# A change to a kernel

A Trainium2 kernel in raw Bass. Each change is traced through the code before it is run; then its result is given, and at the end why.

## The inputs

From the reference program:

~~~python
kernel_name = 'mk_vit_tower_cls_d1_tok_img512_r4_f68a9a'
~~~

The reference program's inputs, by name, type and shape:

~~~text
x: float32 [8, 32, 32, 29]
cls_tok: float32 [1, 1, 128]
L0_tok_W: float32 [29, 128]
L0_attn_qkv_w: float32 [384, 128]
L0_attn_qkv_b: float32 [384]
L0_attn_out_w: float32 [128, 128]
L0_attn_out_b: float32 [128]
L0_ffn_ln1_g: float32 [128]
L0_ffn_ln1_b: float32 [128]
L0_ffn_wq: float32 [128, 128]
L0_ffn_wk: float32 [128, 128]
L0_ffn_wv: float32 [128, 128]
L0_ffn_wo: float32 [128, 128]
L0_ffn_ln2_g: float32 [128]
L0_ffn_ln2_b: float32 [128]
L0_ffn_wr: float32 [128, 64]
L0_ffn_w1: float32 [64, 128, 512]
L0_ffn_b1: float32 [64, 512]
L0_ffn_w2: float32 [64, 512, 128]
L0_ffn_b2: float32 [64, 128]
~~~

## The kernel

This version passes the check below. Parts that the changes do not touch are left out, as marked.

~~~python
from contextlib import ExitStack
import numpy as np
import concourse.bass as bass
from concourse import mybir
ALU = mybir.AluOpType
ACT = mybir.ActivationFunctionType
AX_X = mybir.AxisListType.X
F32 = mybir.dt.float32
F32R = mybir.dt.float32r
BF16 = mybir.dt.bfloat16
I32 = mybir.dt.int32
U32 = mybir.dt.uint32
P = 128
D = 128
H = 8
C = D // H
B = 8
S = 1024
NC = S // P
NT = NC + 1
F_IN = 29
E = 64
F = 512
FC = F // P
TOPK = 2
CAP = 2 * (B * (S + 1) * TOPK // E)
SLOTS = E * CAP
SC = CAP // P
EPS = 1e-5
SCALE = 1.0 / C ** 0.5
def later(n):
    return not (isinstance(n, int) and n == 0)
OUT_OF_BOUNDS = float(1 << 20)
HALF = 64
# ... lines 35 to 51 stand in the diff
    names = []
    if prev:
# ... lines 54 to 60 stand in the diff
    order.sort(key=lambda o: (o[0], o[1], rank.get(o[2], 0)))
    return [o[2] for o in order]
PROLOGUE = list(EMBED + PREPARE) + ["tm0", "tm1"]
FIRST = turns(0, False, True)
# ... lines 65 to 67 left out
class Slot:
    def __init__(self, pair, k, prev=True, nxt=True):
        self.start = False
        self.pair, self.k, self.prev, self.nxt = pair, k, prev, nxt
        self.n = 4 * pair + k
        self.names = CYCLE[k] if prev and nxt else LAST if prev else FIRST
        before = sum(len(c) for c in CYCLE)
# ... lines 75 to 85 left out
        self.pair, self.k = (0, -1) if n < 0 else (B // 2, 0)
        self.prev, self.nxt = n >= 0, n < 0
def build(nc, x, cls_tok, pe, tokW, wq1, wk1, wv1, bq1, bk1, bv1, wo1, bo1,
          ln1g, ln1b, wq2, wk2, wv2, wo2, ln2g, ln2b, wr, w1, b1, w2, b2,
          ident_d, headmask_d, headmaskT_d, lower_d, iota_d, valid_d, out):
    ctx = ExitStack()
    with ctx:
        def sb(name, shape, dt=F32):
            return ctx.enter_context(nc.sbuf_tensor(name, shape, dt))
        def psum(name, shape):
            return ctx.enter_context(nc.psum_tensor(name, shape, F32))
        def sem(name):
            return ctx.enter_context(nc.semaphore(name))
# ... lines 99 to 129 left out
        hb = sb("hb", [P, 2, NT, D])
        G = sb("G", [P, 2, NT, D])
        N = sb("N", [P, NT, D])
        st = sb("st", [P, NT, 6])
        sm = sb("sm", [P, 8, NT])
# ... lines 135 to 143 left out
        vcb = sb("vcb", [P, 2, D])
        qkc = sb("qkc", [P, 2])
        bd = sb("bd", [P, 2, H])
        bdp = sb("bdp", [P, 2, 2, H], F32R)
        mxu = sb("mxu", [P, 2, H, NC, 3])
        mr = sb("mr", [P, H, NC], F32R)
        mT = sb("mT", [NC, 2, P], F32R)
        pck = sb("pck", [P, H, NC])
# ... lines 152 to 159 stand in the diff
        pc = sb("pc", [H, S])
        pcs = sb("pcs", [P, P])
        pcT = sb("pcT", [P, NC, 32])
        cm = sb("cm", [P, D])
        cmv = sb("cmv", [H, D])
        crd = sb("crd", [P, 1])
        x2 = sb("x2", [P, NT, D])
# ... lines 167 to 169 left out
        e1 = sb("e1", [P, TOPK, NT])
        oh = sb("oh", [P, TOPK, NT, E])
        ohs = sb("ohs", [P, NT, E], BF16)
# ... lines 173 to 177 left out
        sidx = sb("sidx", [P, NT, TOPK], U32)
# ... lines 179 to 191 left out
        consts = sb("consts", [P, 5, NT])
# ... lines 193 to 200 left out
        xhc = psX[:, 0:NC * H]
        xrow = psX[0:1, 0:D]
        xm = psX[0:NC, 0:P]
# ... lines 204 to 214 stand in the diff
        T_ATT = H * NC
        UNITS = 2 * T_ATT
        TAKEN_0 = 1024
# ... lines 218 to 220 left out
        def slots(eng, slot):
            slot(Slot(0, 0, prev=False))
# ... lines 223 to 228 left out
        def chain(eng, name, links, count):
            seen = [0]
            def link(ins):
                seen[0] += 1
                assert seen[0] <= links
                ins.then_inc(s[name], 1)
                eng.wait_ge(s[name], links * count + seen[0])
            return link
        block = ctx.enter_context(nc.Block())
        @block.sync
        def _(sp):
# ... lines 240 to 248 left out
            for dst, src in loads:
                sp.dma_start(dst, src).then_inc(s["const"], 16)
# ... lines 251 to 259 left out
            def stack(p, z=None):
                for p0 in (GRP, HALF + GRP):
                    sp.dma_start(qst[p0:p0 + 1, p, :].bitcast(F32), zrow[:, :]).then_inc(s["stk%d" % p], 16)
                if z is not None:
                    sp.wait_ge(s["xfree"], z.turn("k1") + 1)
# ... lines 265 to 355 left out
        def _(pe_):
            pe_.wait_ge(s["const"], 16 * CONSTS)
            pe_.wait_ge(s["init"], 3)
            def turn(z, name):
                v = z.turn(name)
                if later(v):
                    pe_.wait_ge(s["xfree"], v)
# ... lines 363 to 399 left out
            def prepare(z, name):
# ... lines 401 to 403 left out
                if name in ("e0", "e1"):
                    i = int(name[1])
                    if i == 0:
                        pe_.wait_ge(s["x"], 16 * (2 * (z.pair + 1 if z.k == 3 else z.pair) + w + 1))
                    for c in range(4):
                        mm = pe_.matmul(x4[:, c, :], xT[:, (4 * i + c) * P:(4 * i + c + 1) * P], tokw[:, :],
# ... lines 410 to 419 stand in the diff
                    mm = pe_.matmul(psX[:, 1:2], wk[:, a, :], nT[:, 0, 0:1], start=True, stop=True)
                elif name in ("q0", "q1", "k0", "k1"):
                    i = int(name[1])
# ... lines 423 to 425 left out
                elif name == "ck":
                    pe_.wait_ge(s["bd"], j + 1)
# ... lines 428 to 449 left out
                elif name == "pt":
                    pe_.wait_ge(s["pcs"], 16 * (j + 1))
# ... lines 452 to 457 left out
                elif name == "cf":
                    pe_.wait_ge(s["cmk"], j + 1)
# ... lines 460 to 462 left out
            def finish(z, name):
                a, w = (z.k - 1) % 4 // 2, (z.k - 1) % 2
                turn(z, name)
                if name in ("ct0", "ct1"):
                    i = int(name[2])
                    pe_.wait_ge(s["ctx"], H * z.n)
# ... lines 469 to 478 left out
            def route(z, name):
                b = 2 * z.pair if z.k == 3 else 2 * z.pair - 1
                turn(z, name)
                if name in ("xa", "xb"):
                    if name == "xa":
                        pe_.wait_ge(s["x2"], b + 1)
# ... lines 485 to 493 left out
                elif name in ("posa", "posb"):
                    if name == "posa":
                        pe_.wait_ge(s["oh"], b + 1)
# ... lines 497 to 501 left out
            def pe_slot(z):
                n = z.n
                w = z.k % 2
                for h in range(H):
                    for c in range(NC):
# ... lines 507 to 517 left out
                        elif z.prev:
                            values(z.n - 1, 1 - w, H - 1, NC - 1)
                        if c == 1 and h + 2 < H:
                            turn_maxima(z, n, h + 2, "tm%d" % (h + 2))
                        elif c == 1 and z.nxt:
# ... lines 523 to 538 stand in the diff
                prepare(z, name)
            pe_.wait_ge(s["minus"], 16 * H)
            for h in range(3):
                for c in range(NC):
# ... lines 543 to 547 left out
            z = Outside(2 * B)
# ... lines 549 to 555 left out
            pe_.sem_inc(s["hp"], 2 * FC)
            pe_.sem_inc(s["tp"], 2)
            pe_.sem_inc(s["yp"], 2)
# ... lines 559 to 592 left out
                down(2 * g, g, 0)
            down(E - 1, E // 2 - 1, 1)
        @block.scalar
        def _(act):
# ... lines 597 to 608 stand in the diff
                    act.wait_ge(s["mrow%d" % (h % 2)], 16 * (n * (H // 2) + h // 2))
                act.activation(mT[:, h % 2, :], xm, ACT.Copy).then_inc(s["xfree"], 1)
            def take_values(n, h):
                act.wait_ge(s["av"], n * T_ATT + NC * (h + 1))
                act.activation(avs[:, h % 2, :], psV[:, 0:256], ACT.Copy).then_inc(s["avs"], 1)
# ... lines 614 to 622 stand in the diff
                    act.activation(csc[:, 4:5], csc[:, 0:1], ACT.Exp, bias=csc[:, 2:3], scale=SCALE)
                    act.activation(pc[:, :], pc[:, :], ACT.Exp, bias=csc[:, 2:3], scale=SCALE,
                                   accum_out=csc[:, 3:4]).then_inc(s["ce"], 1)
                    return
                act.wait_ge(s["xfull"], z.turn(name) + 1)
                if name in ("nt0", "nt1", "ntc"):
                    if name == "ntc":
                        dst, src = nT[:, 0, 0:1], xcol
                    else:
                        i = int(name[2])
                        dst, src = nT[:, 1 + 4 * i:5 + 4 * i, :].rearrange("p c s -> p (c s)"), psX[:, :]
                    if a == 0:
                        ins = act.activation(dst, src, ACT.Copy)
                    else:
                        ins = act.activation(dst, src, ACT.Identity, bias=c1[:, 0:1], scale=g1[:, 0:1])
                    ins.then_inc(s["xfree"], 1)
                elif name in ("q0", "q1", "k0", "k1"):
# ... lines 640 to 643 left out
                    dst, bias = (qh, bq) if name[0] == "q" else (kh, bk)
                    act.activation(dst[:, 512 * i:512 * i + 512], psX[:, :], ACT.Identity,
                                   bias=bias[:, 0:1] if a == 0 else 0.0).then_inc(s["hi"], 1)
                elif name in ("v0", "v1"):
                    i = int(name[1])
                    act.activation(vt[:, w, 4 * i:4 * i + 4, :, 0:C], x4.rearrange("p c (h e) -> p c h e", h=H),
                                   ACT.Copy).then_inc(s["xfree"], 1)
                elif name == "vc":
                    act.activation(vcb[:, w, :], psX[:, 0:D], ACT.Copy).then_inc(s["xfree"], 1)
                elif name in ("cq0", "cq1"):
                    i = int(name[2])
                    act.activation(pc[:, 512 * i:512 * i + 512], psX[0:H, :], ACT.Copy).then_inc(s["xfree"], 1)
                elif name == "cf":
# ... lines 657 to 667 stand in the diff
                               bias=bv[:, 0:1] if (z.k - 1) % 4 // 2 == 0 else 0.0).then_inc(s["xfree"], 1)
            def route(z, name):
                b = 2 * z.pair if z.k == 3 else 2 * z.pair - 1
                if name == "rexp":
                    act.wait_ge(s["gd"], b + 1)
                    act.activation(rt[:, 1, :], rt[:, 0, :], ACT.Exp).then_inc(s["ge"], 1)
                    return
                dst, src = {"xa": (ctxT[:, 1:5, :], x4), "xb": (ctxT[:, 5:9, :], x4), "xc": (ctxT[:, 0, :], psX[:, 0:P]),
                            "lga": (lg[:, 1:NT, :], psX[:, :].rearrange("p (c e) -> p c e", e=E)),
                            "lgb": (lg[:, 0, :], psX[:, 0:E]),
                            "posa": (pos[:, 1:NT, :], psX[:, :].rearrange("p (c e) -> p c e", e=E)),
# ... lines 679 to 685 stand in the diff
                for h in range(H):
                    for c in range(NC):
                        t = NC * h + c
                        for i in range(2):
                            act.wait_ge(s["p2"], UNITS * n + 2 * t + i + 1)
                            if i == 0 and (t >= 4 or z.prev):
                                act.wait_ge(s["av"], n * T_ATT + t - 3)
                            act.activation(pr[:, t % 4, 512 * i:512 * i + 512], ps[:, (2 * t + i) % 3, :], ACT.Exp,
                                           scale=SCALE).then_inc(s["exp"], 1)
                        if c == 3 and h + 2 < H:
                            class_exp(n, h + 2)
                        elif c == 3 and z.nxt:
                            class_exp(z.n + 1, h + 2 - H)
                        if c == 0 and h >= 1:
                            take_values(n, h - 1)
                        elif c == 0 and z.prev:
                            take_values(z.n - 1, H - 1)
                        if c == 1 and h + 2 < H:
# ... lines 704 to 717 stand in the diff
                prepare(z, name)
            for h in range(2):
                turn_maxima(z, 0, h, "tm%d" % h)
                class_exp(0, h)
            slots(act, act_slot)
            z = Outside(2 * B)
            take_values(z.n - 1, H - 1)
            for name in ("ct0", "ct1"):
# ... lines 726 to 728 left out
            act.sem_inc(s["gl"], FC)
            with act.Fori(0, E // 2) as g:
                for i in range(2):
                    e = 2 * g + i
                    act.wait_ge(s["yp"], e + 1)
                    for f in range(FC):
                        act.wait_ge(s["hp"], FC * (e + 2) + f + 1)
                        act.activation(hid[i][:, f, :], ps[:, f, :],
                                       ACT.Gelu_apprx_tanh, bias=b1t[:, f, bass.ds(e, 1)]).then_inc(s["gl"], 1)
        @block.vector
        def _(dve):
            dve.sem_inc(s["p1u"], TAKEN_0)
# ... lines 741 to 764 left out
            def class_key(n, w, h):
                dve.wait_ge(s["mr"], n * H + h + 1)
                dve.tensor_tensor(pck[:, h, :], mxu[:, w, h, :, 2], mr[:, h, :].bitcast(F32),
                                  ALU.subtract).then_inc(s["pd"], 1)
            def split_values(z, n, w, h, name):
# ... lines 770 to 803 stand in the diff
                    dve.tensor_reduce(csc[:, 1:2], pc[:, 0:512], AX_X, ALU.max)
                    return
                if name == "cmaxb":
                    dve.wait_ge(s["xfree"], z.turn("cq1") + 1)
                    link(dve.tensor_reduce(csc[:, 8:9], pc[:, 512:S], AX_X, ALU.max))
                    link(dve.tensor_tensor(csc[:, 9:10], csc[:, 1:2], csc[:, 0:1], ALU.max))
                    link(dve.tensor_tensor(csc[:, 5:6], csc[:, 9:10], csc[:, 8:9], ALU.max))
                    dve.tensor_scalar(csc[:, 2:3], csc[:, 5:6], -SCALE, None, ALU.mult).then_inc(s["cm"], 1)
                    return
                dve.wait_ge(s["xfull"], z.turn(name) + 1)
                if name in ("e0", "e1"):
                    i = int(name[1])
                    if i == 0:
                        if later(z.pair) or z.k == 3:
                            dve.wait_ge(s["res"], 2 * z.pair + 1 if z.k == 3 else 2 * z.pair)
                        dve.tensor_copy(hb[:, w, 0, :], clst[:, :])
                    dve.tensor_tensor(hb[:, w, 1 + 4 * i:5 + 4 * i, :], x4, pe_t[:, 4 * i:4 * i + 4, :],
                                      ALU.add).then_inc(s["xfree"], 1)
                elif name == "qc":
                    dve.tensor_scalar(qkc[:, 0:1], psX[:, 0:1], bq[:, 0:1] if a == 0 else 0.0, None, ALU.add)
                    ins = dve.tensor_scalar(qkc[:, 1:2], psX[:, 1:2], bk[:, 0:1] if a == 0 else 0.0, None, ALU.add)
                    ins.then_inc(s["xfree"], 1)
                    dve.wait_ge(s["xfree"], z.turn(name) + 1)
                    dve.tensor_scalar(bd[:, 0, :], headmask[:, :], qkc[:, 0:1], None, ALU.mult)
                    link(dve.tensor_scalar(bd[:, 1, :], headmask[:, :], qkc[:, 1:2], None, ALU.mult))
                    link(dve.tensor_copy(bdp[:, :, 0, :], bd[:, :, :]))
                    dve.tensor_tensor(bdp[:, :, 1, :], bd[:, :, :], bdp[:, :, 0, :].bitcast(F32),
                                      ALU.subtract).then_inc(s["bd"], 1)
                elif name in ("q0", "q1", "k0", "k1"):
# ... lines 833 to 839 stand in the diff
                    dve.tensor_reduce(mxu[:, w, :, :, 2], psX[:, 0:2 * NC * H].rearrange(
                        "p (c i h) -> p h c i", i=2, h=H), AX_X, ALU.add).then_inc(s["xfree"], 1)
                elif name == "cc":
                    dve.tensor_copy(csc[:, 0:1], psX[0:H, 0:1]).then_inc(s["xfree"], 1)
                elif name == "pt":
                    dve.tensor_copy(pcT[:, :, 0:H], xhc.rearrange("p (h c) -> p c h", c=NC)).then_inc(s["xfree"], 1)
                    link(dve.tensor_tensor(csc[:, 6:7], csc[:, 3:4], csc[:, 4:5], ALU.add))
                    dve.scalar_tensor_tensor(cmv[:, :], vcb[0:H, w, :], csc[:, 4:5], headmaskT[0:H, :], ALU.mult,
                                             ALU.mult)
                    link(dve.reciprocal(csc[:, 7:8], csc[:, 6:7]))
                    for q in range(4):
                        dve.tensor_copy(crd[32 * q:32 * q + H, :], csc[:, 7:8])
                elif name == "co":
                    dve.tensor_tensor(cm[:, :], psX[:, 0:D], headmaskT[:, :], ALU.mult).then_inc(s["xfree"], 1)
                    dve.sem_inc(s["cmk"], 1)
            def finish(z, name):
                a, w = (z.k - 1) % 4 // 2, (z.k - 1) % 2
                t = (hb if a == 0 else G)[:, w]
# ... lines 858 to 869 stand in the diff
                    ins = dve.tensor_tensor(t[:, cs, :], x4, t[:, cs, :], ALU.add)
                ins.then_inc(s["xfree"], 1)
            def route(z, name, link):
                b = 2 * z.pair if z.k == 3 else 2 * z.pair - 1
                if name == "rmaxa":
                    dve.wait_ge(s["xfree"], z.turn("lgb") + 1)
# ... lines 876 to 878 left out
                elif name == "rmaxb":
                    for c in range(4, NT):
                        ins = dve.max(mv[:, c, :], lg[:, c, :])
                    link(ins)
                    dve.tensor_tensor(rt[:, 0, :], mv[:, :, 1], mv[:, :, 0], ALU.subtract).then_inc(s["gd"], 1)
# ... lines 884 to 886 left out
                elif name == "ridxb":
                    for c in range(4, NT):
                        ins = dve.max_index(mi[:, c, :], mv[:, c, :], lg[:, c, :])
                    link(ins)
                    for k in range(TOPK):
                        ins = dve.scalar_tensor_tensor(e1[:, k, :], mi[:, :, k], 1.0, valid[:, :], ALU.add, ALU.mult)
                    link(ins)
                elif name in ("roha", "rohb"):
                    k = "ab".index(name[3])
                    ins = dve.tensor_tensor(oh[:, k, :, :], iota1[:, :].unsqueeze(1).broadcast_to([P, NT, E]),
                                            e1[:, k, :].unsqueeze(2).broadcast_to([P, NT, E]), ALU.is_equal)
                    if k == 1:
                        ins.then_inc(s["ohr"], 1)
                elif name == "rred":
                    dve.wait_ge(s["ohp"], b + 1)
                    link(dve.tensor_reduce(pk[:, :, :], oh[:, :, :, :], AX_X, ALU.add))
                elif name == "routa":
                    link(dve.tensor_scalar(keep[:, :, :], pk[:, :, :], float(CAP), None, ALU.is_lt))
                    for k in range(TOPK):
# ... lines 906 to 908 left out
                        ins = dve.tensor_scalar(rt[:, 6 + k, :], pk[:, k, :], float(CAP - 1), None, ALU.min)
                    link(ins)
                    for k in range(TOPK):
                        dve.tensor_scalar(rt[:, 8 + k, :], rt[:, 2 + k, :], -OUT_OF_BOUNDS, OUT_OF_BOUNDS - CAP,
                                          ALU.mult, ALU.add)
                        ins = dve.scalar_tensor_tensor(rt[:, 10 + k, :], e1[:, k, :], float(CAP), rt[:, 6 + k, :],
                                                       ALU.mult, ALU.add)
                    link(ins)
                elif name == "routb":
                    dve.wait_ge(s["x2f"], b + 1)
                    for k in range(TOPK):
                        dve.tensor_tensor(sidx[:, :, k], rt[:, 4 + k, :], rt[:, 8 + k, :], ALU.add)
                        ins = dve.tensor_scalar(gidx[:, bass.ds(b, 1), :, k].rearrange("p o c -> p (o c)"),
                                                rt[:, 10 + k, :], -float(CAP), 0.0, ALU.add, ALU.max)
                    ins.then_inc(s["sidx"], 1)
                elif name == "routc":
                    dve.wait_ge(s["ge"], b + 1)
                    link(dve.tensor_scalar(rt[:, 2, :], rt[:, 1, :], 1.0, None, ALU.add))
                    link(dve.reciprocal(rt[:, 3, :], rt[:, 2, :]))
                    dve.wait_ge(s["sidx"], b + 1)
                    link(dve.tensor_tensor(rt[:, 4, :], rt[:, 3, :], rt[:, 1, :], ALU.mult))
                    for k in range(TOPK):
# ... lines 931 to 937 stand in the diff
                w = z.k % 2
                qlink = chain(dve, "qclink", QC_LINKS, z.n + 1)
                rlink = chain(dve, "rlink", R_LINKS, 2 * z.pair if z.k == 3 else 2 * z.pair - 1)
                for h in range(H):
                    for c in range(NC):
# ... lines 943 to 945 left out
                        elif z.nxt:
# ... lines 947 to 949 left out
                        elif c == 0 and z.nxt:
                            row_maxima(z.n + 1, 1 - w, h + 2 - H)
                        if c == 1 and h + 2 < H:
                            class_key(n, w, h + 2)
                        elif c == 1 and z.nxt:
                            class_key(z.n + 1, 1 - w, h + 2 - H)
# ... lines 956 to 979 stand in the diff
                        elif z.nxt:
# ... lines 981 to 987 stand in the diff
                    for i in range(2):
                        maxima(0, 0, h, c, i)
                if h < 2:
                    row_maxima(0, 0, h)
                    class_key(0, 0, h)
# ... lines 993 to 999 stand in the diff
            dve.wait_ge(s["ln"], 2 * z.n)
            for c in range(NT):
                ins = dve.tensor_scalar(x2[:, c, :], G[:, 1, c, :], sm[:, 4, c:c + 1], sm[:, 3, c:c + 1], ALU.mult,
                                        ALU.add)
            ins.then_inc(s["x2g"], 1)
            dve.wait_ge(s["x2g"], B)
            dve.tensor_tensor(x2[:, :, :], x2[:, :, :], g2[:, :].unsqueeze(1).broadcast_to([P, NT, D]),
                              ALU.mult).then_inc(s["x2g"], 1)
            dve.wait_ge(s["x2g"], B + 1)
            dve.tensor_tensor(x2[:, :, :], x2[:, :, :], c2[:, :].unsqueeze(1).broadcast_to([P, NT, D]),
                              ALU.add).then_inc(s["x2"], 1)
            rlink = chain(dve, "rlink", R_LINKS, B - 1)
            for name in DVE_ROUTE:
                route(z, name, rlink)
            dve.wait_ge(s["gated"], B)
            dve.sem_inc(s["attended"], 1)
            dve.sem_inc(s["yo"], 2)
            dve.sem_inc(s["xt"], 1)
            dve.sem_inc(s["ws"], 2)
            def take_slots(e, g, i):
# ... lines 1020 to 1023 left out
                dve.tensor_tensor(xl[i], psX[:, :], xh[i].bitcast(F32), ALU.subtract).then_inc(s["xt"], 1)
# ... lines 1025 to 1027 left out
                dve.tensor_tensor(w1l[i], w1t[i], w1h[i].bitcast(F32), ALU.subtract).then_inc(s["ws"], 1)
            def take_down(e, g, i):
# ... lines 1030 to 1032 left out
                dve.tensor_tensor(yout[i], ps[:, 4 + i, :].rearrange("p (c d) -> p c d", d=D),
                                  b2t[i].unsqueeze(1).broadcast_to([P, SC, D]), ALU.add).then_inc(s["yo"], 1)
# ... lines 1035 to 1043 left out
            dve.sem_inc(s["fin"], 2)
            dve.wait_ge(s["yst0"], 16 * (E // 2))
            dve.wait_ge(s["yst1"], 16 * (E // 2))
            with dve.Fori(0, B // 4) as g:
# ... lines 1048 to 1053 left out
                for m in range(4):
# ... lines 1055 to 1058 left out
                    for c in range(NT):
                        ins = dve.scalar_tensor_tensor(fin[m][:, c, :], rows[2 * i][:, c, :], gg[:, m, c, 0:1],
                                                       fin[m][:, c, :], ALU.mult, ALU.add)
                    ins.then_inc(s["done"], 1)
                    dve.wait_ge(s["done"], b + 1)
                    for c in range(NT):
                        ins = dve.scalar_tensor_tensor(fin[m][:, c, :], rows[2 * i + 1][:, c, :], gg[:, m, c, 1:2],
                                                       fin[m][:, c, :], ALU.mult, ALU.add)
                    ins.then_inc(s["fin"], 1)
        @block.gpsimd
        def _(pool):
# ... lines 1070 to 1073 left out
            pool.sem_inc(s["x2f"], 1)
            pool.sem_inc(s["ysf"], 2)
            last_slot = pool.to_reg(SLOTS - 1)
            for i, value in enumerate((-0.5, 0.5, 1.0 / D, EPS, -1.0)):
                pool.memset(consts[:, i, :], value).then_inc(s["consts"], 1)
            pool.wait_ge(s["consts"], 5)
            pool.wait_ge(s["clear"], 1)
            pool.wait_ge(s["const"], 16 * CONSTS)
            def norm(count, src=None, dst=None, add=None):
                link = chain(pool, "lnlink", LN_LINKS, count)
                pool.wait_ge(s["st"], count + 1)
                v = [sm[:, i, :] for i in range(8)]
                k = [consts[:, i, :] for i in range(5)]
                pool.tensor_tensor(v[0], st[:, :, 1], st[:, :, 4], ALU.add)
                pool.tensor_tensor(v[1], st[:, :, 1], st[:, :, 4], ALU.subtract)
                link(pool.tensor_tensor(v[2], st[:, :, 2], st[:, :, 5], ALU.add))
                pool.tensor_tensor(v[6], v[0], k[1], ALU.mult)
                pool.tensor_tensor(v[3], v[1], k[1], ALU.mult)
                link(pool.tensor_tensor(v[5], v[2], k[2], ALU.mult))
                if dst is not None:
                    link(pool.tensor_tensor(dst, src, v[6].unsqueeze(2).broadcast_to([P, NT, D]), ALU.subtract))
                    pool.tensor_tensor(src, src, add, ALU.add).then_inc(s["res"], 1)
                pool.tensor_tensor(v[7], v[3], v[3], ALU.mult)
                link(pool.tensor_tensor(v[0], v[5], k[3], ALU.add))
                link(pool.tensor_tensor(v[2], v[0], v[7], ALU.add))
                link(pool.tensor_tensor(v[4], v[2], k[0], ALU.pow))
                if dst is None:
                    link(pool.tensor_tensor(v[5], v[6], v[4], ALU.mult))
                    pool.tensor_tensor(v[3], v[5], k[4], ALU.mult).then_inc(s["ln"], 1)
# ... lines 1103 to 1122 stand in the diff
                pool.tensor_tensor(x2[:, :, :], x2[:, :, :], g2[:, :].unsqueeze(1).broadcast_to([P, NT, D]),
                                   ALU.mult).then_inc(s["x2g"], 1)
                pool.wait_ge(s["x2g"], b + 1)
                pool.tensor_tensor(x2[:, :, :], x2[:, :, :], c2[:, :].unsqueeze(1).broadcast_to([P, NT, D]),
# ... lines 1127 to 1134 stand in the diff
                pool.tensor_tensor(ohs[:, :, :], oh[:, 0, :, :], oh[:, 1, :, :], ALU.add).then_inc(s["ohs"], 1)
                pool.wait_ge(s["ohs"], b + 1)
                link(pool.tensor_tensor(run[:, 0, :], run[:, NT, :], ones_bf[:, 0:E], ALU.mult))
                for c in range(NT):
                    link(pool.tensor_tensor(run[:, c + 1, :], run[:, c, :], ohs[:, c, :], ALU.add))
                pool.sem_inc(s["oh"], 1)
            def ranks(b, turn):
                pool.wait_ge(s["xfree"], turn + 1)
                for k in range(TOPK):
                    ins = pool.tensor_tensor(oh[:, k, :, :], oh[:, k, :, :], pos[:, :, :], ALU.mult)
                ins.then_inc(s["ohp"], 1)
            def scatter(b):
                pool.wait_ge(s["sidx"], b + 1)
                pool.wait_ge(s["tick"], b + 1)
                pool.tensor_tensor(tick[:, :], tick[:, :], tick[:, :], ALU.mult).then_inc(s["tick"], 1)
                for c in range(NT):
                    for k in range(TOPK):
                        pool.indirect_dma_start(
                            out=slots_in, out_offset=bass.IndirectOffsetOnAxis(ap=sidx[:, c, k:k + 1], axis=0),
                            in_=x2[:, c, :], in_offset=None, bounds_check=last_slot,
                            oob_is_err=False).then_inc(s["scat"], 16)
                pool.wait_ge(s["scat"], 16 * NT * TOPK * b + 16 * NT * TOPK)
                pool.sem_inc(s["x2f"], 1)
            def pool_slot(z):
                n = z.n
                w = z.k % 2
                for h in range(H):
                    if h + 2 < H:
                        class_share(n, w, h + 2)
                    elif z.nxt:
                        class_share(z.n + 1, 1 - w, h + 2 - H)
                    if not z.prev:
# ... lines 1167 to 1175 stand in the diff
                    if h == 4 and z.prev and z.k in (3, 0):
                        running(2 * z.pair if z.k == 3 else 2 * z.pair - 1)
                        ranks(2 * z.pair if z.k == 3 else 2 * z.pair - 1, z.turn("posb"))
                if not z.prev:
                    pool.wait_ge(s["zeroed"], 16 * E)
                if z.prev and z.k in (3, 0):
                    scatter(2 * z.pair if z.k == 3 else 2 * z.pair - 1)
                    if z.k == 0:
                        for i in range(2):
                            pool.wait_ge(s["resd%d" % i], 16 * z.pair)
# ... lines 1186 to 1190 left out
            pool.wait_ge(s["x2"], B)
            pool.tensor_tensor(G[:, 1], G[:, 1], hb[:, 1], ALU.add).then_inc(s["res"], 1)
# ... lines 1193 to 1195 left out
            with pool.Fori(0, E // 2) as g:
# ... lines 1197 to 1201 left out
                for i in range(2):
                    pool.wait_ge(s["yst%d" % i], 16 * g + 16)
                    pool.sem_inc(s["ysf"], 1)
            pool.wait_ge(s["yst0"], 16 * (E // 2))
            pool.wait_ge(s["yst1"], 16 * (E // 2))
            with pool.Fori(0, B // 4) as g:
                for m in range(4):
# ... lines 1209 to 1212 left out
                    pool.tensor_tensor(tick[:, :], tick[:, :], tick[:, :], ALU.mult).then_inc(s["tick"], 1)
# ... lines 1214 to 1271 left out
~~~

## The check

Each version is built for the chip and then run in the instruction-level simulator with its race detector on. The run must end, and the outputs must be finite and agree with the reference within bounds. A version can fail by a data race, a semaphore race, a deadlock, NaN or inf, wrong values, a read of memory that it has not written, or a refusal by the build. The simulator fills memory that was never written with NaN and refuses most reads of bytes that still belong to an earlier tile. The race detector takes semaphore waits and drains, with what follows from them, as order. Queue order serves between TensorE's matmuls and transposes, except in the row-tile case below; on another engine it does not order a compute instruction's write after an earlier compute instruction's read, whatever the distance. It also counts as data races, when nothing orders them, two engines on one PSUM bank and 32-partition quadrant, reads included; two matmuls from different row tiles of one tiling mode into one bank and quadrant; and two Pool instructions in which different Q7 cores both read or both write the same 16 partitions, the cores being counted from each operand's start partition. A wait on an engine's compute instruction covers its earlier compute instructions. Most reads of SBUF or PSUM bytes last written under another tensor's name are refused, padding included.

## Change 1, to the kernel above

~~~diff
--- before.py
+++ after.py
@@ -35,17 +35,24 @@
 GRP = 3 * C
 STEP = {
     "tv7": 2, "ct0": 3, "ct1": 4, "oc": 5, "o0": 6, "o1": 7,
-    "stat0a": 7, "stat0b": 8, "stat0c": 9, "norm0a": 13, "norm0b": 14, "norm0c": 15,
-    "e0": 14, "e1": 15, "stat1a": 16, "stat1b": 17, "stat1c": 18, "norm1a": 22, "norm1b": 23, "norm1c": 25,
-    "nt0": 24, "nt1": 26, "q0": 28, "q1": 29, "k0": 31, "k1": 32, "ntc": 34, "qc": 36, "ck": 38,
+    "stat0a": 7, "stat0b": 8, "stat0c": 9,
+    "e0": 14, "e1": 15, "stat1a": 16, "stat1b": 17, "stat1c": 18,
+    "n1": 22, "n2": 22, "n3": 22, "n4": 23, "n5": 23, "n6": 24, "n7": 24, "n8": 25, "n0": 26,
+    "nt0": 24, "nt1": 26, "q0": 28, "k0": 29, "q1": 31, "k1": 32, "ntc": 34, "qc": 36, "ck": 38,
     "cc": 39, "vc": 47, "v0": 48, "v1": 50,
     "cq0": 52, "cmaxa": 52, "cq1": 53, "cmaxb": 53, "cexp": 55, "pt": 60, "co": 61, "cf": 63,
     "xa": 40, "xb": 42, "xc": 44, "lga": 45, "lgb": 46, "rmaxa": 46, "rmaxb": 47, "rexp": 50, "ridxa": 48,
     "ridxb": 49, "roha": 50, "rohb": 51, "posa": 55, "posb": 56, "rred": 58, "routa": 59, "routb": 60, "routc": 61,
 }
+EARLY = {
+    "n1": 13, "n2": 14, "n3": 15, "n4": 16, "n5": 17, "n6": 18, "n7": 20, "n8": 21, "n0": 22,
+    "nt0": 18, "q0": 20, "k0": 22, "nt1": 23, "q1": 26, "k1": 29, "ntc": 30, "qc": 31, "ck": 34, "cc": 36,
+}
+def step(name, k):
+    return EARLY.get(name, STEP[name]) if k in (1, 2) else STEP[name]
 FINISH = ("tv7", "ct0", "ct1", "oc", "o0", "o1")
 EMBED = ("e0", "e1")
-PREPARE = ("nt0", "nt1", "q0", "q1", "k0", "k1", "ntc", "qc", "ck", "cc", "vc", "v0", "v1",
+PREPARE = ("nt0", "q0", "k0", "nt1", "q1", "k1", "ntc", "qc", "ck", "cc", "vc", "v0", "v1",
            "cq0", "cq1", "pt", "co", "cf")
 ROUTE = ("xa", "xb", "xc", "lga", "lgb", "posa", "posb")
 def turns(k, prev, nxt):
@@ -54,7 +61,7 @@
         names += FINISH + (ROUTE if k in (3, 0) else ())
     if nxt:
         names += (EMBED if k in (3, 0) else ()) + PREPARE
-    order = [(STEP[n], 1, n) for n in names]
+    order = [(step(n, k), 1, n) for n in names]
     order += [(NC * h + 1, 0, "tm%d" % (h + 2)) for h in range(H) if nxt or h + 2 < H]
     order += [(NC * h + 3, 0, "tv%d" % (h - 1)) for h in range(1, H)]
     rank = {n: i for i, n in enumerate(FINISH + EMBED + PREPARE + ROUTE)}
@@ -152,8 +159,9 @@
         pr = sb("pr", [P, 4, S])
         avs = sb("avs", [P, 2, 256])
         U = sb("U", [P, 2, NC, H, C])
-        Ut = sb("Ut", [P, NC, H, C])
-        den = sb("den", [P, 2, NC, H])
+        Ux = sb("Ux", [P, NC, C + 1])
+        rden = sb("rden", [P, NC])
+        Ut = sb("Ut", [P, NC, H, C + 1])
         clc = sb("clc", [P, 2])
         ctxT = sb("ctxT", [P, NT, P])
         csc = sb("csc", [H, 10])
@@ -204,11 +212,11 @@
         xav = psX[:, 0:2 * P]
         names = """const clear minus cls init zeroed attended x
             xfull xfree stk0 stk1 stk2 stk3 mrow0 mrow1 p1 p1u mr p2 exp av avs pd pe ut
-            st ln lnlink biased hi qclink ohr ohp bd cm ce cmk ctx x2 gd ge rlink consts ohs runlink oh scat sidx gated rden x2g pcs normg normn x2f res resd0 resd1
+            st ln lnlink bothlink biased hi qclink ohr ohp bd cm ce cmk ctx x2 gd ge rlink consts ohs runlink oh scat sidx gated rden x2g pcs normg normn x2f res resd0 resd1
             wa0 wa1 wb0 wb1 bb0 bb1 xi0 xi1 tp xt xh wh ws hp gl yp yo yst0 yst1 done
             tick gi ga0 ga1 rs0 rs1 rs2 rs3 fin stored out0 out1 out2 out3 ysf""".split()
         s = {n: sem("s_" + n) for n in names}
-        LN_LINKS, QC_LINKS, R_LINKS, RUN_LINKS = 6, 7, 10, 10
+        LN_LINKS, BOTH_LINKS, QC_LINKS, R_LINKS, RUN_LINKS = 6, 9, 7, 10, 10
         CONSTS = 26
         STK = 16 * (12 + 2)
         U_HEAD = 2 * NC
@@ -410,10 +418,11 @@
                                         start=True, stop=True)
                 elif name in ("nt0", "nt1"):
                     i = int(name[2])
-                    pe_.wait_ge(s["normn"], 3 * j + 2 + i)
+                    pe_.wait_ge(s["normn"], NT * j + 4 + 4 * i)
                     for c in range(4):
                         mm = pe_.transpose(x4[:, c, :], N[:, 1 + 4 * i + c, :], ident[:, :])
                 elif name == "ntc":
+                    pe_.wait_ge(s["normn"], NT * j + NT)
                     mm = pe_.transpose(psX[:, 0:P], N[:, 0, :], ident[:, :])
                 elif name == "qc":
                     pe_.matmul(psX[:, 0:1], wq[:, a, :], nT[:, 0, 0:1], start=True, stop=True)
@@ -523,16 +532,16 @@
                             turn_maxima(z, z.n + 1, h + 2 - H, "tm%d" % (h + 2))
                         if c == 3 and h >= 1:
                             turn_values(z, n, h - 1, "tv%d" % (h - 1))
-                        if z.prev and t == STEP["tv7"]:
+                        if z.prev and t == step("tv7", z.k):
                             turn_values(z, z.n - 1, H - 1, "tv7")
                         for name in FINISH[1:]:
-                            if z.prev and t == STEP[name]:
+                            if z.prev and t == step(name, z.k):
                                 finish(z, name)
                         for name in EMBED + PREPARE:
-                            if name in z.names and t == STEP[name]:
+                            if name in z.names and t == step(name, z.k):
                                 prepare(z, name)
                         for name in ROUTE:
-                            if name in z.names and t == STEP[name]:
+                            if name in z.names and t == step(name, z.k):
                                 route(z, name)
             z = Outside(-1)
             for name in EMBED + PREPARE:
@@ -597,12 +606,7 @@
             act.wait_ge(s["const"], 16 * CONSTS)
             def class_exp(n, h):
                 act.wait_ge(s["pd"], n * H + h + 1)
-                act.activation(pck[:, h, :], pck[:, h, :], ACT.Exp, scale=SCALE).then_inc(s["pe"], 1)
-            def normalise(src, dst, part):
-                for c in range(3 * part, 3 * part + 3):
-                    ins = act.activation(dst[:, c, :], src[:, c, :], ACT.Identity, bias=sm[:, 3, c:c + 1],
-                                         scale=sm[:, 4, c:c + 1])
-                return ins
+                act.activation(Ut[:, :, h, C], pck[:, h, :], ACT.Exp, scale=SCALE).then_inc(s["pe"], 1)
             def turn_maxima(z, n, h, name):
                 act.wait_ge(s["xfull"], z.turn(name) + 1)
                 if h >= 2 or later(n):
@@ -614,9 +618,11 @@
             def prepare(z, name):
                 j = z.n + 1
                 a, w = (z.k + 1) % 4 // 2, (z.k + 1) % 2
-                if name.startswith("norm1"):
+                if name in NORM:
+                    c = int(name[1])
                     act.wait_ge(s["ln"], 2 * z.n + 2 if not z.start else 1)
-                    normalise(hb[:, w] if a == 0 else G[:, w], N, "abc".index(name[5])).then_inc(s["normn"], 1)
+                    act.activation(N[:, c, :], hb[:, w, c, :], ACT.Identity, bias=sm[:, 3, c:c + 1],
+                                   scale=sm[:, 4, c:c + 1]).then_inc(s["normn"], 1)
                     return
                 if name == "cexp":
                     act.wait_ge(s["cm"], j + 1)
@@ -657,11 +663,6 @@
                     act.activation(clc[:, w:w + 1], xcol, ACT.Identity,
                                    bias=bv[:, 0:1] if a == 0 else 0.0).then_inc(s["xfree"], 1)
             def finish(z, name):
-                if name.startswith("norm0"):
-                    w = (z.k - 1) % 2
-                    act.wait_ge(s["ln"], 2 * z.n + 1)
-                    normalise(hb[:, w], G[:, w], "abc".index(name[5])).then_inc(s["normg"], 1)
-                    return
                 i = int(name[2])
                 act.wait_ge(s["xfull"], z.turn(name) + 1)
                 act.activation(ctxT[:, 1 + 4 * i:5 + 4 * i, :].rearrange("p c s -> p (c s)"), psX[:, :], ACT.Identity,
@@ -679,7 +680,8 @@
                             "posb": (pos[:, 0, :], psX[:, 0:E])}[name]
                 act.wait_ge(s["xfull"], z.turn(name) + 1)
                 act.activation(dst, src, ACT.Copy).then_inc(s["xfree"], 1)
-            ACT_PREPARE = ("norm1a", "norm1b", "norm1c", "nt0", "nt1", "q0", "q1", "k0", "k1", "ntc", "vc", "v0", "v1", "cq0", "cq1", "cexp", "cf")
+            NORM = ("n1", "n2", "n3", "n4", "n5", "n6", "n7", "n8", "n0")
+            ACT_PREPARE = NORM + ("nt0", "q0", "k0", "nt1", "q1", "k1", "ntc", "vc", "v0", "v1", "cq0", "cq1", "cexp", "cf")
             ACT_ROUTE = ("xa", "xb", "xc", "lga", "lgb", "rexp", "posa", "posb")
             def act_slot(z):
                 n = z.n
@@ -704,14 +706,14 @@
                             turn_maxima(z, n, h + 2, "tm%d" % (h + 2))
                         elif c == 1 and z.nxt:
                             turn_maxima(z, z.n + 1, h + 2 - H, "tm%d" % (h + 2))
-                        for name in ("ct0", "ct1") + (("norm0a", "norm0b", "norm0c") if z.k in (1, 2) else ()):
-                            if z.prev and t == STEP[name]:
+                        for name in ("ct0", "ct1"):
+                            if z.prev and t == step(name, z.k):
                                 finish(z, name)
                         for name in ACT_PREPARE:
-                            if z.nxt and t == STEP[name]:
+                            if z.nxt and t == step(name, z.k):
                                 prepare(z, name)
                         for name in ACT_ROUTE:
-                            if z.prev and z.k in (3, 0) and t == STEP[name]:
+                            if z.prev and z.k in (3, 0) and t == step(name, z.k):
                                 route(z, name)
             z = Outside(-1)
             for name in ACT_PREPARE:
@@ -770,34 +772,30 @@
                 dve.wait_ge(s["xfull"], z.turn(name) + 1)
                 dve.wait_ge(s["ut"], n * H + h + 1)
                 v4 = xav.rearrange("p (i j e) -> p j i e", i=2, j=4)
-                dve.tensor_tensor(U[:, w, :, h, :].rearrange("p (j i) e -> p j i e", i=2), v4[:, :, :, 0:C],
-                                  Ut[:, :, h, :].rearrange("p (j i) e -> p j i e", i=2), ALU.add)
-                dve.tensor_tensor(den[:, w, :, h].rearrange("p (j i) -> p j i", i=2), v4[:, :, :, C],
-                                  pck[:, h, :].rearrange("p (j i) -> p j i", i=2), ALU.add).then_inc(s["xfree"], 1)
-            def weigh(z, w, h, name):
+                dve.tensor_tensor(Ux[:, :, :].rearrange("p (j i) e -> p j i e", i=2), v4[:, :, :, 0:C + 1],
+                                  Ut[:, :, h, :].rearrange("p (j i) e -> p j i e", i=2), ALU.add).then_inc(s["xfree"], 1)
+            def weigh(z, name):
                 dve.wait_ge(s["xfree"], z.turn(name) + 1)
-                dve.reciprocal(den[:, w, :, h], den[:, w, :, h]).then_inc(s["rden"], 1)
+                dve.reciprocal(rden[:, :], Ux[:, :, C]).then_inc(s["rden"], 1)
             def divide(n, w, h):
                 dve.wait_ge(s["rden"], n * H + h + 1)
-                dve.tensor_tensor(U[:, w, :, h, :], U[:, w, :, h, :], den[:, w, :, h].unsqueeze(2).broadcast_to(
-                    [P, NC, C]), ALU.mult).then_inc(s["ctx"], 1)
-            def statistics(src, count, part):
+                dve.tensor_tensor(U[:, w, :, h, :], Ux[:, :, 0:C], rden[:, :].unsqueeze(2).broadcast_to([P, NC, C]),
+                                  ALU.mult).then_inc(s["ctx"], 1)
+            def statistics(src, count, part, both=False):
                 if part == 0 and later(count):
                     dve.wait_ge(s["ln"], count)
                 for c in range(3 * part, 3 * part + 3):
                     ins = dve.bn_stats(st[:, c, :], src[:, c, :])
                 if part == 2:
-                    ins.then_inc(s["st"], 1)
+                    ins.then_inc(s["st"], 2 if both else 1)
             def prepare(z, name, link):
                 j = z.n + 1
                 a, w = (z.k + 1) % 4 // 2, (z.k + 1) % 2
                 if name.startswith("stat1"):
                     part = "abc".index(name[5])
-                    if a == 1:
-                        dve.wait_ge(s["normg"], 3 * (2 * z.pair + w) + part + 1)
-                    elif part == 0:
+                    if part == 0:
                         dve.wait_ge(s["xfree"], z.turn("e1") + 1)
-                    statistics(hb[:, w] if a == 0 else G[:, w], 0 if z.start else 2 * z.n + 1, part)
+                    statistics(hb[:, w], 0 if z.start else 2 * z.n + 1, part)
                     return
                 if name == "cmaxa":
                     dve.wait_ge(s["xfree"], z.turn("cq0") + 1)
@@ -833,7 +831,7 @@
                     i = int(name[1])
                     cs = slice(512 * i, 512 * i + 512)
                     hi, lo, bias = (qh, ql, bq) if name[0] == "q" else (kh, kl, bk)
-                    dve.wait_ge(s["hi"], 4 * j + (1 if name[0] == "q" else 3) + i)
+                    dve.wait_ge(s["hi"], 4 * j + (1 if name[0] == "q" else 2) + 2 * i)
                     dve.scalar_tensor_tensor(lo[:, cs], psX[:, :], bias[:, 0:1] if a == 0 else 0.0,
                                              hi[:, cs].bitcast(F32), ALU.add, ALU.subtract).then_inc(s["xfree"], 1)
                 elif name == "ck":
@@ -858,12 +856,14 @@
                 if name.startswith("stat0"):
                     part = "abc".index(name[5])
                     dve.wait_ge(s["xfree"], z.turn("o1" if part else "o0") + 1)
-                    statistics(t, 2 * z.n - (1 if isinstance(z, Outside) else 0), part)
+                    statistics(t, 2 * z.n - (1 if isinstance(z, Outside) else 0), part, a == 0)
                     return
                 dve.wait_ge(s["xfull"], z.turn(name) + 1)
                 if name == "oc":
                     if a == 0:
                         dve.wait_ge(s["biased"], 2 * z.pair + w + 1)
+                    else:
+                        dve.wait_ge(s["normg"], 2 * z.pair + (1 if z.k == 3 else 0))
                     ins = dve.tensor_tensor(t[0:1, 0, :], xrow, t[0:1, 0, :], ALU.add)
                 else:
                     cs = slice(1 + 4 * int(name[1]), 5 + 4 * int(name[1]))
@@ -931,7 +931,8 @@
                         ins = dve.tensor_tensor(gate[:, bass.ds(b, 1), :, k].rearrange("p o c -> p (o c)"),
                                                 rt[:, 3 + k, :], keep[:, k, :], ALU.mult)
                     ins.then_inc(s["gated"], 1)
-            DVE_PREPARE = ("stat1a", "stat1b", "stat1c", "q0", "q1", "k0", "k1", "qc", "ck", "cc", "cmaxa", "cmaxb", "pt", "co")
+            STATISTICS = ("stat1a", "stat1b", "stat1c")
+            DVE_PREPARE = ("q0", "k0", "q1", "k1", "qc", "ck", "cc", "cmaxa", "cmaxb", "pt", "co")
             DVE_ROUTE = ("rmaxa", "rmaxb", "ridxa", "ridxb", "roha", "rohb", "rred", "routa", "routb", "routc")
             def dve_slot(z):
                 n = z.n
@@ -956,24 +957,24 @@
                         if c == 4 and h >= 1:
                             split_values(z, n, w, h - 1, "tv%d" % (h - 1))
                         if c == 5 and h >= 1:
-                            weigh(z, w, h - 1, "tv%d" % (h - 1))
+                            weigh(z, "tv%d" % (h - 1))
                         if c == 6 and h >= 1:
                             divide(n, w, h - 1)
                         if z.prev:
-                            if t == STEP["tv7"]:
+                            if t == step("tv7", z.k):
                                 split_values(z, z.n - 1, 1 - w, H - 1, "tv7")
-                                weigh(z, 1 - w, H - 1, "tv7")
+                                weigh(z, "tv7")
                                 divide(z.n - 1, 1 - w, H - 1)
                             for name in ("oc", "o0", "o1", "stat0a", "stat0b", "stat0c"):
-                                if t == STEP[name]:
+                                if t == step(name, z.k):
                                     finish(z, name)
                         if z.nxt:
-                            for name in (EMBED if z.k in (3, 0) else ()) + DVE_PREPARE:
-                                if t == STEP[name]:
+                            for name in (EMBED + STATISTICS if z.k in (3, 0) else ()) + DVE_PREPARE:
+                                if t == step(name, z.k):
                                     prepare(z, name, qlink)
                         if z.prev and z.k in (3, 0):
                             for name in DVE_ROUTE:
-                                if t == STEP[name]:
+                                if t == step(name, z.k):
                                     route(z, name, rlink)
                         if h + 3 < H:
                             maxima(n, w, h + 3, c, 1)
@@ -981,7 +982,7 @@
                             maxima(z.n + 1, 1 - w, h + 3 - H, c, 1)
             z = Outside(-1)
             qlink = chain(dve, "qclink", QC_LINKS, 0)
-            for name in EMBED + DVE_PREPARE:
+            for name in EMBED + STATISTICS + DVE_PREPARE:
                 prepare(z, name, qlink)
             for h in range(3):
                 for c in range(NC):
@@ -993,7 +994,7 @@
             slots(dve, dve_slot)
             z = Outside(2 * B)
             split_values(z, z.n - 1, 1, H - 1, "tv7")
-            weigh(z, 1, H - 1, "tv7")
+            weigh(z, "tv7")
             divide(z.n - 1, 1, H - 1)
             for name in ("oc", "o0", "o1", "stat0a", "stat0b", "stat0c"):
                 finish(z, name)
@@ -1103,20 +1104,41 @@
                     return
                 pool.tensor_tensor(dst, dst, v[4].unsqueeze(2).broadcast_to([P, NT, D]), ALU.mult
                                    ).then_inc(s["ln"], 1)
+            def norm_both(z):
+                w = (z.k - 1) % 2
+                link = chain(pool, "bothlink", BOTH_LINKS, 2 * z.pair + (z.k - 1))
+                pool.wait_ge(s["st"], 2 * z.n + 2)
+                v = [sm[:, i, :] for i in range(8)]
+                k = [consts[:, i, :] for i in range(5)]
+                pool.tensor_tensor(v[0], st[:, :, 1], st[:, :, 4], ALU.add)
+                pool.tensor_tensor(v[1], st[:, :, 1], st[:, :, 4], ALU.subtract)
+                link(pool.tensor_tensor(v[2], st[:, :, 2], st[:, :, 5], ALU.add))
+                pool.tensor_tensor(v[6], v[0], k[1], ALU.mult)
+                pool.tensor_tensor(v[3], v[1], k[1], ALU.mult)
+                link(pool.tensor_tensor(v[5], v[2], k[2], ALU.mult))
+                link(pool.tensor_tensor(v[7], v[3], v[3], ALU.mult))
+                link(pool.tensor_tensor(v[0], v[5], v[7], ALU.add))
+                pool.tensor_tensor(v[2], v[0], k[3], ALU.add)
+                link(pool.tensor_scalar(v[1], v[0], 1.0 + EPS, EPS * EPS, ALU.mult, ALU.add))
+                link(pool.tensor_tensor(v[4], v[1], k[0], ALU.pow))
+                link(pool.tensor_tensor(v[7], v[6], v[4], ALU.mult))
+                pool.tensor_tensor(v[3], v[7], k[4], ALU.mult).then_inc(s["ln"], 2)
+                link(pool.tensor_tensor(v[5], v[2], k[0], ALU.pow))
+                link(pool.tensor_tensor(G[:, w], hb[:, w], v[6].unsqueeze(2).broadcast_to([P, NT, D]), ALU.subtract))
+                pool.tensor_tensor(G[:, w], G[:, w], v[5].unsqueeze(2).broadcast_to([P, NT, D]), ALU.mult
+                                   ).then_inc(s["normg"], 1)
+                pool.sem_inc(s["lnlink"], 2 * LN_LINKS)
             def norm_next(z):
                 a, w = (z.k + 1) % 4 // 2, (z.k + 1) % 2
                 count = 0 if z.start else 2 * z.n + 1
                 norm(count)
                 if a == 0:
-                    pool.wait_ge(s["normn"], 3 * (z.n + 1) + 3)
+                    pool.wait_ge(s["normn"], NT * (z.n + 1) + NT)
                     pool.tensor_tensor(hb[:, w], hb[:, w], bo[:, :].unsqueeze(1).broadcast_to([P, NT, D]),
                                        ALU.add).then_inc(s["biased"], 1)
             def norm_last(z):
-                a, w = (z.k - 1) % 4 // 2, (z.k - 1) % 2
-                if a == 0:
-                    norm(2 * z.n)
-                else:
-                    norm(2 * z.n, G[:, w], x2[:, :, :], hb[:, w])
+                w = (z.k - 1) % 2
+                norm(2 * z.n, G[:, w], x2[:, :, :], hb[:, w])
             def expert_input(z):
                 b = 2 * z.pair if z.k == 3 else 2 * z.pair - 1
                 pool.wait_ge(s["ln"], 2 * z.n + 1)
@@ -1127,8 +1149,8 @@
                                    ALU.add).then_inc(s["x2"], 1)
             def class_share(n, w, h):
                 pool.wait_ge(s["pe"], n * H + h + 1)
-                pool.tensor_tensor(Ut[:, :, h, :], vcb[:, w, C * h:C * h + C].unsqueeze(1).broadcast_to([P, NC, C]),
-                                   pck[:, h, :].unsqueeze(2).broadcast_to([P, NC, C]), ALU.mult).then_inc(s["ut"], 1)
+                pool.tensor_tensor(Ut[:, :, h, 0:C], vcb[:, w, C * h:C * h + C].unsqueeze(1).broadcast_to([P, NC, C]),
+                                   Ut[:, :, h, C:C + 1].broadcast_to([P, NC, C]), ALU.mult).then_inc(s["ut"], 1)
             def running(b):
                 link = chain(pool, "runlink", RUN_LINKS, b)
                 pool.wait_ge(s["ohr"], b + 1)
@@ -1167,9 +1189,11 @@
                         for e in range(h * E // H, (h + 1) * E // H):
                             pool.dma_start(slots_in[e * CAP:(e + 1) * CAP, :].rearrange("(c p) d -> p c d", p=P),
                                            G[:, 0, 0:SC, :]).then_inc(s["zeroed"], 16)
-                    if h == 0 and z.prev:
+                    if h == 0 and z.k in (1, 2):
+                        norm_both(z)
+                    if h == 0 and z.prev and z.k in (3, 0):
                         norm_last(z)
-                    if h == 0 and z.nxt:
+                    if h == 0 and z.nxt and z.k in (3, 0):
                         norm_next(z)
                     if h == 0 and z.prev and z.k in (3, 0):
                         expert_input(z)
~~~

### Trace

1. The hunks in order.
- STEP/EARLY/step: new per-slot timing for k=1,2. PREPARE becomes nt0,q0,k0,nt1,q1,k1.
- Buffers: `den` [P,2,NC,H] goes. `Ux` [P,NC,17] and `rden` [P,NC] come, and Ut gains a column.
- Semaphores: `bothlink`, BOTH_LINKS = 9.
- PE: `normn` thresholds, now nine increments for each `j`.
- ACT: class_exp writes Ut column C; normalise splits into n1..n8,n0, reading hb; norm0 is removed.
- DVE: split_values/weigh/divide go through Ux and rden; statistics increments `st` by 2; `hi` counts; a `normg` wait in oc; stat1 only for k=3,0 and the prologue.
- Pool: norm_both replaces norm_last plus norm_next at k=1,2; class_share reads Ut column C.

2. Is the fused norm the same arithmetic? With variance v, the two norms scale by 1/sqrt(v+e) and then by 1/sqrt(v/(v+e)+e). The product is 1/sqrt(v(1+e)+e²). The line `pool.tensor_scalar(v[1], v[0], 1.0 + EPS, EPS * EPS, ALU.mult, ALU.add)` followed by pow -0.5 gives it, and v3 = -mean·scale. G gets (hb-mean)·(v+e)^-0.5 through v5. The values agree.

3. Link counts. The link calls in norm_both are v2, v5, v7, v0, v1, v4, v7, v5 and the G subtract: 9. The counts 2*pair+k-1 run 0,1,2,3 and so on up to 7. `lnlink`: prologue 6, slot 0 makes 12, k=1 adds 12 (24), k=2 adds 12 (36), and k=3's norm_last with count 6 starts from 36. Every rewritten sm row has a link between its last Pool reader and its writer: v0 is read by v6 before v5's link, and v3 is read by v7 at v7's own link. This closes.

4. `st` and `ln`. For n=1, stat0c brings `st` from 2 to 4 and norm_both waits for 4. `ln` goes from 2 to 4 and n1 waits for 2n+2 = 4. For n=2 both reach 6. For n=3, norm_last makes 7 and norm_next 8. The increment of 2 on a compute instruction is a build question: the Trainium skill's summary speaks of compute increments of 1, which does not plainly forbid 2. A small doubt stays.

5. `normn`. n1..n4 give 4, n8 gives 8, n0 gives 9. nt0 waits NT*j+4, nt1 NT*j+8, ntc NT*j+9, matching the rows transposed. The bo addition waits NT*(n+1)+9, after all reads of hb. ACT order at t=18 is n6 then nt0, and n4 came at 16, so no cycle forms. `normg`: k=3 at pair p wants 2p+1 and k=0 wants 2p; the writes at k=1,2 supply them. The overwrite of G follows `pool.wait_ge(s["resd%d" % i], 16 * z.pair)` in slot k=0, or `zeroed` for pair 0.

6. Do the reordered q and k turns agree? ACT's `hi` runs q0=1, k0=2, q1=3, k1=4, and DVE waits 4j + (1 or 2) + 2i: the same. PE's loop and turns() use one step() and one PREPARE rank. The stack's wait on k1 still covers all four. The ACT lines that guard qh are left out.

7. Ut column C. ACT writes it after `pd`. DVE's class_key for that head follows the earlier image's split_values of the head, which waited on `ut`, so the old Pool and DVE reads are covered. Pool waits `pe` before reading the column, and DVE waits `ut`. This closes.

8. Ux is one buffer for all heads, where U and den had a place per head. Suspicion: does anything order divide's read of Ux for head h before split_values writes Ux for head h+1? Both are Vector instructions, and the check says queue order there does not order a write after an earlier read. Within one head the chain holds: split increments xfree, weigh waits for it, weigh increments rden, and divide waits for that.

9. Middle trip. divide(h-1) sits at c=6 of iteration h, and the next split at c=4 of h+1. Between them class_key at c=1 has `dve.wait_ge(s["mr"], n * H + h + 1)`. The row_maxima lines are left out. If row_maxima, called at c=0 on DVE, is what increments `mr`, that wait covers divide. The mr handoff fits only the maxima calculated there. Across two slots, head 7's split at t=2 follows the class_key at c=1 in the same way. These trips appear ordered.

10. Last slot, n=15, k=3, with nxt false. Iteration 5 still has class_key for head 7 at c=1, before the split of head 4 at c=4. From h=6 no class_key runs. split(5) at t=51 follows divide(4) at t=45, with the routing link of rmaxb at t=47 between: ordered. split(6) at t=59 follows divide(5) at t=53, with `link(dve.tensor_reduce(pk[...` of rred at t=58 between: ordered. divide(6) runs at t=61 (h=7, c=6), and c=7 has no maxima without nxt.

11. After the slots the code goes straight to `split_values(z, z.n - 1, 1, H - 1, "tv7")`. Its waits are xfull for the outside tv7 turn and `ut` for head 7. Could either imply that divide(6) has ended? `ut` for head 7 comes from Pool's class_share at iteration 5, long before. xfull comes from PE's tv7 transposes, which need the earlier xfree turns and avs. The last xfree increment before them is split(6) itself at t=59, which precedes divide(6). avs follows PE's value matmuls and ACT's exponentials, whose scores need nothing DVE does after t=61. divide(6) signals only `ctx`, and the printed wait on it, in PE's ct0, comes after tv7. PE's outside lines are partly left out, but the printed ct0 is where `ctx` is consumed.

12. So divide(6) reading `Ux[:, :, 0:C]` and split(7) writing `Ux[:, :, :]` have no wait between them. The Trainium skill likewise does not let Vector's pipeline flush stand for a semaphore between dependent instructions. weigh(7)'s write of rden is safe, because its xfree wait on split(7) covers divide(6). In the old code the head 7 split wrote U and den at head 7's own index, so this pair did not exist.

13. Remaining places. Net SBUF growth is 320 bytes per partition. The split has one PSUM input and one SBUF input, and 17 of the 32 columns in xav; U is now written only by divide.

14. Ranking. The unordered Ux overwrite at the tail is present on every schedule. The increment by 2 is only a mild build doubt. The forecast is a data race on Ux between the last slot's final divide and the split that follows the loop.

Verdict before the run: it fails with a data race (chance of passing: 17 in 100).

### Result

The version passed the check. It also gave the right result on a Trainium2 chip.

## Why change 1 passed

A near version deadlocked:

~~~text
DeadlockException: Deadlock detected!
simulate(): machine quiescent with 19 timeline(s) still parked — deadlock:
  core 0 I-12527: parked on SemWait { wait: SyncWait { sync_type: semaphore, id: 108, ant_name: Some("s_xfull"), wait_mode: sem_ge_imm, wait_value: Some(36), wait_reg: None }, receive_overhead_ns: 8 }
  core 0 I-163: parked on SemWait { wait: SyncWait { sync_type: semaphore, id: 109, ant_name: Some("s_xfree"), wait_mode: sem_ge_imm, wait_value: Some(37), wait_reg: None }, receive_overhead_ns: 0 }
[cut]
~~~

From that version to this one (the hunks that bear on the fault; 5 others are left out):

~~~diff
--- before.py
+++ after.py
@@ -39,5 +39,5 @@
     "e0": 14, "e1": 15, "stat1a": 16, "stat1b": 17, "stat1c": 18,
     "n1": 22, "n2": 22, "n3": 22, "n4": 23, "n5": 23, "n6": 24, "n7": 24, "n8": 25, "n0": 26,
-    "nt0": 24, "nt1": 26, "q0": 28, "q1": 29, "k0": 31, "k1": 32, "ntc": 34, "qc": 36, "ck": 38,
+    "nt0": 24, "nt1": 26, "q0": 28, "k0": 29, "q1": 31, "k1": 32, "ntc": 34, "qc": 36, "ck": 38,
     "cc": 39, "vc": 47, "v0": 48, "v1": 50,
     "cq0": 52, "cmaxa": 52, "cq1": 53, "cmaxb": 53, "cexp": 55, "pt": 60, "co": 61, "cf": 63,
~~~

The place most easily broken is the shared count `hi`. ACT raises it once per q or k part in turn order, while DVE waits for `4 * j + (1 if name[0] == "q" else 2) + 2 * i`. That is right only for the order q0, k0, q1, k1. The line that keeps it for k=0 and 3 is `"q0": 28, "k0": 29, "q1": 31, "k1": 32`; EARLY (20, 22, 26, 29) and PREPARE keep it elsewhere.

The near version had q1 at 29 and k0 at 31. The prologue takes turns 0 to 21: two EMBED, eighteen PREPARE, tm0 and tm1. In slot 0, q0 is then turn 33, q1 34, k0 35 and k1 36. At q1 with j=1, ACT has brought `hi` to 6, but DVE waits for 7. The seventh increment is k0's, which needs PE's k0 turn, and that needs DVE to free q1. The printed waits fit exactly: `s_xfull` 36 is k0's turn plus one, likely ACT, and `s_xfree` 37 is k1's plus one, likely SP's `z.turn("k1") + 1`. DVE's own wait on `hi` is not among the printed lines; it would be in the cut part. The rule comes from the code: a counted wait must follow the producer's order.

The trace in hindsight. Steps 12 and 14 overreached. Step 11 noted that PE's outside lines are partly left out, yet step 12 concluded that divide(6) and split(7) "have no wait between them", and step 14 made it "present on every schedule". The printed lines do not show all of `dve_slot`, so certainty was not available. The passing version contains this very pair, and its run reported no race.

Step 4's doubt over raising `st` by 2 did not materialise: the build accepted it.

Step 6 reached the real hazard and counted `hi` correctly, but rested on "one step() and one PREPARE rank". The rank breaks only ties; the STEP and EARLY numbers set the order. Checking 28, 29, 31, 32 and 20, 22, 26, 29 against the four `hi` values would have closed it properly.

To carry over. When turns that share one counting semaphore are reordered, check every schedule table that sets the producer's order against each consumer's threshold. A missing wait inferred around omitted code is only a possible race, not a certain one.
